# A change to a kernel

A Trainium2 kernel in raw Bass. Each change is traced through the code before it is run; then its result is given, and at the end why.

## The reference

~~~python
import numpy as np
import jax
import jax.numpy as jnp
def _softmax(x, axis=-1):
    return jax.nn.softmax(x, axis=axis)
def _gelu(x):
    return jax.nn.gelu(x, approximate=True)
def _silu(x):
    return jax.nn.silu(x)
def _sigmoid(x):
    return jax.nn.sigmoid(x)
def _layernorm(x, axis=-1, eps=1e-05):
    m = jnp.mean(x, axis=axis, keepdims=True)
    v = jnp.var(x, axis=axis, keepdims=True)
    return (x - m) / jnp.sqrt(v + eps)
def _scatter_add(tgt, idx, src, axis=0):
    return tgt.at[idx].add(src)
def _segment_sum(src, seg, n):
    return jax.ops.segment_sum(src, seg, n)
kernel_name = 'mk_rec_standalone_d1_rec_r8_cd14e1'
def setup_inputs(seed: int=0):
    np.random.seed(seed)
    _w = jnp.asarray
    def _rec_inputs():
        import jax
        import jax.numpy as jnp
        _rk = jax.random.key(seed)
        r_F = -7.10856e-05 + 0.999911 * jax.random.normal(jax.random.fold_in(_rk, 1), (2048, 64, 128), jnp.float32)
        return r_F
    r_F = _rec_inputs()
    def _L0_rec_setup():
        import jax, jax.numpy as jnp
        import numpy as np
        B, NF, D = (1024, 64, 128)
        key = jax.random.key(seed)
        k1, k2, k3, k4 = jax.random.split(key, 4)
        F = jax.random.normal(k1, (B, NF, D), dtype=jnp.float32)
        W = jax.random.normal(k2, (NF, NF, D), dtype=jnp.float32) * 0.05
        K_w = jax.random.normal(k3, (D, D), dtype=jnp.float32) * (1.0 / np.sqrt(D))
        Q_w = jax.random.normal(k4, (D, D), dtype=jnp.float32) * (1.0 / np.sqrt(D))
        return {'F': F, 'W': W, 'K_w': K_w, 'Q_w': Q_w}
    _L0_rec_all = _L0_rec_setup()
    _L0_rec_in = {k: v for k, v in _L0_rec_all.items() if k in ('W', 'K_w', 'Q_w')}
    del _L0_rec_all
    return {'r_F': r_F, 'L0_rec_W': _L0_rec_in['W'], 'L0_rec_K_w': _L0_rec_in['K_w'], 'L0_rec_Q_w': _L0_rec_in['Q_w']}
def reference(r_F, L0_rec_W, L0_rec_K_w, L0_rec_Q_w):
    import jax
    import jax.numpy as jnp
    def _L0_rec_ref(F, W, K_w, Q_w):
        import jax, jax.numpy as jnp
        import numpy as np
        B, NF, D = (1024, 64, 128)
        Kf = jnp.einsum('bjd,ed->bje', F, K_w)
        S = jnp.einsum('bid,bjd->bij', F, Kf)
        out = jnp.einsum('bij,ijd->bid', S, W)
        out = out + jnp.einsum('bid,ed->bie', F, Q_w)
        return out
    y = _L0_rec_ref(r_F, L0_rec_W, L0_rec_K_w, L0_rec_Q_w)
    return y
_drawn_inputs = setup_inputs
def setup_inputs(seed=0):
    import zlib
    import numpy as np
    out = dict(_drawn_inputs(seed))
    spreads = {}
    factors = {}
    for name, (base, spread) in spreads.items():
        noise = np.random.default_rng([zlib.crc32(name.encode()), seed]).standard_normal(out[name].shape)
        drawn = base * np.exp(spread * noise) if base else spread * noise
        out[name] = jnp.asarray(drawn.astype(out[name].dtype))
    for name, factor in factors.items():
        out[name] = (out[name] * factor).astype(out[name].dtype)
    return out
~~~

## The kernel

This version passes the check below.

~~~python
from contextlib import ExitStack
import concourse.bass as bass
from concourse import mybir
F32 = mybir.dt.float32
F32R = mybir.dt.float32r
ALU = mybir.AluOpType
COPY = mybir.ActivationFunctionType.Copy
P = 128
D = 128
N = 64
B = 2048
TILES = B // P
UNITS = 8
UB = P // UNITS
TOK = UB * N
KP = UB // 2
HALF = N // 2
IR = HALF // UNITS
BANK = 512
CK = BANK // (2 * N)
CHUNKS = UNITS * TOK // BANK
FIRST = 4
PIECES = FIRST * TOK // BANK
PAIRS = UNITS // 2
RING = 6
SPLIT = 3
OBUF = 4
WARM = 8
BOTH = [v for v in range(FIRST, TILES * UNITS) if v in (4, 5) or v >= UNITS and v % UNITS in (0, 4, 6)]
def build(nc, f_0, f_t, k_t, q_t, w, out):
    with ExitStack() as ctx:
        def sbuf(name, shape, dt=F32):
            return ctx.enter_context(nc.sbuf_tensor(name, shape, dt))
        def psum(name, shape):
            return ctx.enter_context(nc.psum_tensor(name, shape, F32))
        def sem(name):
            return ctx.enter_context(nc.semaphore(name))
        f_ring = sbuf("f_ring", [D, RING, 2, KP, 2, N])
        f_hi = sbuf("f_hi", [D, SPLIT, TOK], F32R)
        f_lo = sbuf("f_lo", [D, SPLIT, TOK], F32R)
        kf = sbuf("kf", [D, UNITS, KP, 2, N])
        s_t = sbuf("s_t", [P, HALF, P])
        w_sb = sbuf("w_sb", [P, HALF, D])
        q_out = sbuf("q_out", [D, 2, N, P])
        o_sb = sbuf("o_sb", [D, OBUF, 2, IR * P])
        k_raw = sbuf("k_raw", [D, D])
        q_raw = sbuf("q_raw", [D, D])
        k_hi = sbuf("k_hi", [D, D], F32R)
        k_lo = sbuf("k_lo", [D, D], F32R)
        q_hi = sbuf("q_hi", [D, D], F32R)
        q_lo = sbuf("q_lo", [D, D], F32R)
        zeros = sbuf("zeros", [D, BANK], F32R)
        ps = psum("ps", [P, 8, BANK])
        f_half = [sem(f"f_half{n}") for n in range(4)]
        f_first = [sem(f"f_first{n}") for n in range(PIECES)]
        f_in = [sem(f"f_in{n}") for n in range(RING)]
        k_in, q_in, w_in = sem("k_in"), sem("q_in"), sem("w_in")
        o_stored = [sem(f"o_stored{n}") for n in range(OBUF)]
        zeros_done = sem("zeros_done")
        khi_done, klo_done = sem("khi_done"), sem("klo_done")
        qhi_done, qlo_done = sem("qhi_done"), sem("qlo_done")
        fhi_first, fhi_dve, flo_first = sem("fhi_first"), sem("fhi_dve"), sem("flo_first")
        fhi_done, flo_done = sem("fhi_done"), sem("flo_done")
        k_done, kf_copied = sem("k_done"), sem("kf_copied")
        q_done, q_copied = sem("q_done"), sem("q_copied")
        s_done, s_copied, s_copied_act = sem("s_done"), sem("s_copied"), sem("s_copied_act")
        o_done, out_done = sem("o_done"), sem("out_done")
        def wait(eng, semaphore, count):
            if count > 0:
                eng.wait_ge(semaphore, count)
        def f_cols(c):
            return f_ring[:, c // 4, c // 2 % 2, c % 2 * CK:(c % 2 + 1) * CK, :, :].rearrange("d k h i -> d (k h i)")
        def f_half_cols(h):
            return f_ring[:, 0, 0, h * (CK // 2):(h + 1) * (CK // 2), :, :].rearrange("d k h i -> d (k h i)")
        def half_cols(h):
            return slice(h * (BANK // 2), (h + 1) * (BANK // 2))
        def piece_cols(c):
            return slice(c % 2 * BANK, (c % 2 + 1) * BANK)
        def f_unit(v):
            return f_ring[:, v // 2 % RING, v % 2, :, :, :].rearrange("d k h i -> d (k h i)")
        def f_loads(v):
            return v // 2 // RING + (1 if v // 2 % RING >= 2 else 0)
        def scores_of(p):
            return ps[:, 2 * p:2 * p + 2, :].rearrange("p e (k s m) -> p s m (e k)", k=KP, s=2)
        def same_cols(p):
            return slice(2 * p * KP, 2 * (p + 1) * KP)
        def cross_cols(p):
            return slice(N + 2 * p * KP, N + 2 * (p + 1) * KP)
        lower, upper = slice(0, N), slice(N, P)
        block = ctx.enter_context(nc.Block())
        @block.sync
        def _(sp):
            def load_half(h):
                sp.dma_start(f_half_cols(h), f_0[h // 2, :, half_cols(h % 2)]).then_inc(f_half[h], 16)
            def load_first(c):
                sp.dma_start(f_cols(c), f_0[c, :, :]).then_inc(f_first[c], 16)
            def load_f(p):
                sp.dma_start(f_ring[:, p % RING, :, :, :, :].rearrange("d u k h i -> d (u k h i)"),
                             f_t[p, :, :]).then_inc(f_in[p % RING], 16)
            def load_next(t, j):
                p = t * PAIRS + j + RING
                if p < TILES * PAIRS:
                    sp.wait_ge(s_done, t * UNITS + 2 * j + 2)
                    load_f(p)
            def store(t, k):
                n = t * UNITS + k
                sp.wait_ge(out_done, n + 1)
                sp.dma_start(out[t, k, :, :],
                             o_sb[:, n % OBUF, :, :].rearrange("d s n -> d (s n)")).then_inc(o_stored[n % OBUF], 16)
            load_half(0)
            load_half(2)
            load_half(3)
            for c in range(2, PIECES):
                load_first(c)
            for p in range(2, RING):
                load_f(p)
            sp.dma_start(w_sb[:, :, :].rearrange("j m d -> j (m d)"), w).then_inc(w_in, 16)
            for t in range(TILES):
                if t >= 1:
                    for k in range(4, 7):
                        store(t - 1, k)
                load_next(t, 0)
                if t >= 1:
                    store(t - 1, 7)
                for j in range(1, PAIRS):
                    load_next(t, j)
                for k in range(4):
                    store(t, k)
            for k in range(4, UNITS):
                store(TILES - 1, k)
            for n in range(OBUF):
                sp.wait_ge(o_stored[n], 16 * (TILES * UNITS // OBUF))
        @block.scalar
        def _(act):
            def split_half(h):
                act.wait_ge(f_half[h], 16)
                nc.scalar.activation(f_hi[:, 0, half_cols(h)], f_half_cols(h), COPY).then_inc(fhi_first, 1)
            def split_first(c):
                act.wait_ge(f_first[c], 16)
                wait(act, q_done, 2 * (c // 2 - SPLIT) + 2)
                nc.scalar.activation(f_hi[:, c // 2 % SPLIT, piece_cols(c)], f_cols(c), COPY).then_inc(fhi_first, 1)
            def split_f(v):
                if v >= TILES * UNITS:
                    return
                act.wait_ge(f_in[v // 2 % RING], 16 * f_loads(v))
                act.wait_ge(q_done, 2 * (v - SPLIT) + 2)
                nc.scalar.activation(f_hi[:, v % SPLIT, :], f_unit(v), COPY).then_inc(fhi_done, 1)
            def copy_kf(t, c):
                act.wait_ge(k_done, t * CHUNKS + c + 1)
                nc.scalar.activation(kf[:, c // 2, c % 2 * CK:(c % 2 + 1) * CK, :, :].rearrange("d k h i -> d (k h i)"),
                                     ps[:, 2 * c % 8, :], COPY).then_inc(kf_copied, 1)
            def copy_q(t, c):
                act.wait_ge(q_done, t * CHUNKS + c + 1)
                if c == 0:
                    wait(act, out_done, (t - 1) * UNITS)
                at = c * CK
                nc.scalar.activation(
                    q_out[:, t % 2, :, :].rearrange("d i (h b) -> d i h b", h=2)[:, :, :, at:at + CK],
                    ps[:, (2 * c + 1) % 8, :].rearrange("d (k h i) -> d i h k", k=CK, h=2),
                    COPY).then_inc(q_copied, 1)
            def copy_s(t, p):
                act.wait_ge(s_done, t * UNITS + 2 * p + 2)
                src, same, cross = scores_of(p), same_cols(p), cross_cols(p)
                nc.scalar.activation(s_t[:, :, same], src[:, 0, :, :], COPY)
                nc.scalar.activation(s_t[upper, :, cross], src[lower, 1, :, :], COPY)
                nc.scalar.activation(s_t[lower, :, cross], src[upper, 1, :, :], COPY).then_inc(s_copied_act, 1)
            act.dma_start(k_raw[:, :], k_t).then_inc(k_in, 16)
            act.dma_start(f_half_cols(1), f_0[0, :, half_cols(1)]).then_inc(f_half[1], 16)
            act.dma_start(q_raw[:, :], q_t).then_inc(q_in, 16)
            act.wait_ge(k_in, 16)
            nc.scalar.activation(k_hi[:, :], k_raw[:, :], COPY).then_inc(khi_done, 1)
            split_half(0)
            split_half(1)
            act.wait_ge(q_in, 16)
            nc.scalar.activation(q_hi[:, :], q_raw[:, :], COPY).then_inc(qhi_done, 1)
            split_half(2)
            split_half(3)
            copy_kf(0, 0)
            copy_q(0, 0)
            split_first(3)
            copy_kf(0, 1)
            copy_q(0, 1)
            copy_kf(0, 2)
            split_first(5)
            copy_q(0, 2)
            copy_kf(0, 3)
            copy_q(0, 3)
            split_first(7)
            for c in range(4, CHUNKS):
                copy_kf(0, c)
                copy_q(0, c)
                if c == 7:
                    split_f(6)
                if c == 9:
                    split_f(7)
                if c == 13:
                    split_f(9)
            split_f(10)
            for t in range(1, TILES):
                copy_s(t - 1, 1)
                copy_s(t - 1, 3)
                for c in range(CHUNKS):
                    copy_kf(t, c)
                    copy_q(t, c)
                    if c % 4 == 1:
                        split_f(t * UNITS + 3 + c // 2)
                split_f((t + 1) * UNITS + 2)
            copy_s(TILES - 1, 1)
            copy_s(TILES - 1, 3)
        @block.vector
        def _(dve):
            def low_half(h):
                dve.wait_ge(fhi_first, h + 1)
                nc.vector.tensor_tensor(f_lo[:, 0, half_cols(h)], f_half_cols(h), f_hi[:, 0, half_cols(h)].bitcast(F32),
                                        ALU.subtract).then_inc(flo_first, 1)
            def low_piece(c):
                slot, cols = c // 2 % SPLIT, piece_cols(c)
                nc.vector.tensor_tensor(f_lo[:, slot, cols], f_cols(c), f_hi[:, slot, cols].bitcast(F32),
                                        ALU.subtract).then_inc(flo_first, 1)
            def low_first(c):
                dve.wait_ge(fhi_first, (c + 7) // 2)
                low_piece(c)
            def both_first(c):
                dve.wait_ge(f_first[c], 16)
                wait(dve, q_done, 2 * (c // 2 - SPLIT) + 2)
                nc.vector.tensor_copy(f_hi[:, c // 2 % SPLIT, piece_cols(c)], f_cols(c)).then_inc(fhi_dve, 1)
                dve.wait_ge(fhi_dve, c // 2)
                low_piece(c)
            def low_unit(v):
                nc.vector.tensor_tensor(f_lo[:, v % SPLIT, :], f_unit(v), f_hi[:, v % SPLIT, :].bitcast(F32),
                                        ALU.subtract).then_inc(flo_done, 1)
            def low_f(v):
                if v >= TILES * UNITS:
                    return
                dve.wait_ge(fhi_done, sum(1 for x in range(FIRST, v + 1) if x not in BOTH))
                low_unit(v)
            def both_f(v):
                if v >= TILES * UNITS:
                    return
                dve.wait_ge(f_in[v // 2 % RING], 16 * f_loads(v))
                dve.wait_ge(q_done, 2 * (v - SPLIT) + 2)
                nc.vector.tensor_copy(f_hi[:, v % SPLIT, :], f_unit(v)).then_inc(fhi_dve, 1)
                dve.wait_ge(fhi_dve, 3 + sum(1 for x in BOTH if x <= v))
                low_unit(v)
            def copy_s(t, p):
                dve.wait_ge(s_done, t * UNITS + 2 * p + 2)
                src, same, cross = scores_of(p), same_cols(p), cross_cols(p)
                nc.vector.tensor_copy(s_t[:, :, same], src[:, 0, :, :])
                nc.vector.tensor_copy(s_t[upper, :, cross], src[lower, 1, :, :])
                nc.vector.tensor_copy(s_t[lower, :, cross], src[upper, 1, :, :]).then_inc(s_copied, 1)
            def sum_out(t, k):
                n = t * UNITS + k
                dve.wait_ge(o_done, n + 1)
                if k == 0:
                    dve.wait_ge(q_copied, (t + 1) * CHUNKS)
                wait(dve, o_stored[n % OBUF], n // OBUF * 16)
                bank = 2 * k % 8
                nc.vector.tensor_tensor(
                    o_sb[:, n % OBUF, :, :], ps[:, bank:bank + 2, :],
                    q_out[:, t % 2, :, :].rearrange("d (s m) b -> d s (m b)", s=2)[:, :, k * IR * P:(k + 1) * IR * P],
                    ALU.add).then_inc(out_done, 1)
            def sum_last(half, k):
                n = (TILES - 1) * UNITS + half * 4 + k
                dve.wait_ge(o_done, n + 1)
                if half == 0 and k == 0:
                    dve.wait_ge(q_copied, TILES * CHUNKS)
                dve.wait_ge(o_stored[n % OBUF], n // OBUF * 16)
                bank = 2 * k % 8
                nc.vector.tensor_tensor(
                    o_sb[:, n % OBUF, :, :].rearrange("d s (x b) -> d s x b", b=KP * 4),
                    ps[:, bank:bank + 2, :].rearrange("d s (x b) -> d s x b", b=KP * 4),
                    q_out[:, (TILES - 1) % 2, :, :].rearrange("d (s m) (h b) -> d s (m h) b", s=2, h=2)[
                        :, :, k * 4 * IR:(k + 1) * 4 * IR, half * KP * 4:(half + 1) * KP * 4],
                    ALU.add).then_inc(out_done, 1)
            nc.vector.memset(zeros[:, :].bitcast(F32), 0.0).then_inc(zeros_done, 1)
            dve.wait_ge(khi_done, 1)
            nc.vector.tensor_tensor(k_lo[:, :], k_raw[:, :], k_hi[:, :].bitcast(F32),
                                    ALU.subtract).then_inc(klo_done, 1)
            low_half(0)
            low_half(1)
            dve.wait_ge(qhi_done, 1)
            nc.vector.tensor_tensor(q_lo[:, :], q_raw[:, :], q_hi[:, :].bitcast(F32),
                                    ALU.subtract).then_inc(qlo_done, 1)
            low_half(2)
            low_half(3)
            for c in range(2, PIECES, 2):
                both_first(c)
                low_first(c + 1)
            both_f(4)
            both_f(5)
            low_f(6)
            low_f(7)
            both_f(8)
            low_f(9)
            for t in range(TILES):
                v = (t + 1) * UNITS
                copy_s(t, 0)
                low_f(v + 2)
                copy_s(t, 2)
                low_f(v + 3)
                both_f(v + 4)
                low_f(v + 5)
                both_f(v + 6)
                low_f(v + 7)
                both_f(v + 8)
                low_f(v + 9)
                if t < TILES - 1:
                    for k in range(UNITS):
                        sum_out(t, k)
            for half in range(2):
                for k in range(4):
                    sum_last(half, k)
        @block.tensor
        def _(pe):
            def three(dst, w_hi, w_lo, hi, lo):
                nc.tensor.matmul(dst, w_hi[:, :], hi, start=True, stop=False)
                nc.tensor.matmul(dst, w_hi[:, :], lo, start=False, stop=False)
                return nc.tensor.matmul(dst, w_lo[:, :], hi, start=False, stop=True)
            def k_product(c):
                three(ps[:, 2 * c % 8, :], k_hi, k_lo, f_hi[:, c // 2 % SPLIT, piece_cols(c)],
                      f_lo[:, c // 2 % SPLIT, piece_cols(c)]).then_inc(k_done, 1)
            def q_product(c):
                three(ps[:, (2 * c + 1) % 8, :], q_hi, q_lo, f_hi[:, c // 2 % SPLIT, piece_cols(c)],
                      f_lo[:, c // 2 % SPLIT, piece_cols(c)]).then_inc(q_done, 1)
            def k_halves(c):
                for h in range(2):
                    pe.wait_ge(flo_first, 2 * c + h + 1)
                    ins = three(ps[:, 2 * c, half_cols(h)], k_hi, k_lo, f_hi[:, 0, half_cols(2 * c + h)],
                                f_lo[:, 0, half_cols(2 * c + h)])
                ins.then_inc(k_done, 1)
            def project(t):
                for c in range(CHUNKS):
                    n = t * CHUNKS + c
                    if n < 2:
                        k_halves(n)
                        if n == 0:
                            pe.wait_ge(qlo_done, 1)
                        q_product(n)
                        continue
                    if n < PIECES:
                        pe.wait_ge(flo_first, n + 3)
                    elif n % 2 == 0:
                        pe.wait_ge(flo_done, n // 2 - FIRST + 1)
                    if c >= 4:
                        pe.wait_ge(kf_copied, n - 3)
                    elif t >= 1:
                        pe.wait_ge(s_copied_act if c % 2 else s_copied, (t - 1) * 2 + c // 2 + 1)
                    k_product(n)
                    if c >= 4:
                        pe.wait_ge(q_copied, n - 3)
                    q_product(n)
            def scores(t, e):
                v = t * UNITS + e
                for k in range(KP):
                    for h in range(2):
                        rows = f_ring[:, v // 2 % RING, v % 2, k, h, :].rearrange("d (s m) -> d s m", s=2)
                        if h:
                            rows = rows[:, ::-1, :]
                        ins = nc.tensor.matmul(ps[h * N:(h + 1) * N, e, k * N:(k + 1) * N],
                                               kf[:, e, k, h, :], rows, start=True, stop=True)
                ins.then_inc(s_done, 1)
            def scores_tile(t):
                for e in range(UNITS):
                    if t == 0:
                        pe.wait_ge(kf_copied, max(2 * e + 2, 13 + e // 2))
                        if e % 2:
                            pe.wait_ge(q_copied, 13 + e // 2)
                    elif e % 2 == 0:
                        pe.wait_ge(out_done, (t - 1) * UNITS + 5 + e // 2)
                    scores(t, e)
            def row_block(t, k):
                bank = 2 * k % 8
                for x in range(IR):
                    m = k * IR + x
                    for s in range(2):
                        half = slice(s * N, (s + 1) * N)
                        cols = s_t[half, m, :].rearrange("p (h b) -> p h b", h=2)
                        if s:
                            cols = cols[:, ::-1, :]
                        ins = nc.tensor.matmul(ps[:, bank + s, x * P:(x + 1) * P], w_sb[half, m, :], cols,
                                               start=True, stop=True)
                ins.then_inc(o_done, 1)
            def rows_tile(t):
                if t == 0:
                    pe.wait_ge(w_in, 16)
                for k in range(UNITS):
                    if k < 4:
                        pe.wait_ge(kf_copied, (t + 1) * CHUNKS + 13 + k)
                        pe.wait_ge(q_copied, (t + 1) * CHUNKS + 13 + k)
                    else:
                        pe.wait_ge(out_done, t * UNITS + k - 3)
                    row_block(t, k)
            def rows_last(part):
                t = TILES - 1
                for k in range(4):
                    if part == 0:
                        pe.wait_ge(s_copied_act if k % 2 else s_copied, t * 2 + k // 2 + 1)
                        if k == 0:
                            pe.wait_ge(s_copied_act, t * 2 + 1)
                    else:
                        pe.wait_ge(out_done, t * UNITS + k + 1)
                    bank = 2 * k % 8
                    for x in range(2 * IR):
                        m = k * 2 * IR + x
                        for s in range(2):
                            half = slice(s * N, (s + 1) * N)
                            cols = s_t[half, m, :].rearrange("p (h b) -> p h b", h=2)[
                                :, :, part * KP * 4:(part + 1) * KP * 4]
                            if s:
                                cols = cols[:, ::-1, :]
                            ins = nc.tensor.matmul(ps[:, bank + s, x * N:(x + 1) * N], w_sb[half, m, :], cols,
                                                   start=True, stop=True)
                    ins.then_inc(o_done, 1)
            pe.wait_ge(zeros_done, 1)
            for n in range(WARM):
                nc.tensor.matmul(ps[:, 0, :], zeros[:, :P], zeros[:, :], start=True, stop=True)
            pe.wait_ge(klo_done, 1)
            project(0)
            for t in range(TILES):
                scores_tile(t)
                if t < TILES - 1:
                    project(t + 1)
                    rows_tile(t)
            for part in range(2):
                rows_last(part)
def kernel(r_F, L0_rec_W, L0_rec_K_w, L0_rec_Q_w):
    import numpy as np
    import concourse.bacc as bacc
    from concourse.bass_utils import run_bass_kernel_spmd
    f = np.asarray(r_F).reshape(B // (2 * UB), 2 * TOK, D)
    arrays = {
        "f_0": np.ascontiguousarray(f[:2].reshape(PIECES, BANK, D).transpose(0, 2, 1)),
        "f_t": np.ascontiguousarray(f.transpose(0, 2, 1)),
        "k_t": np.ascontiguousarray(np.asarray(L0_rec_K_w).T),
        "q_t": np.ascontiguousarray(np.asarray(L0_rec_Q_w).T),
        "w": np.ascontiguousarray(np.asarray(L0_rec_W).reshape(2, HALF, N, D).transpose(0, 2, 1, 3)).reshape(P, HALF * D),
    }
    nc = bacc.Bacc("TRN2", target_bir_lowering=False, num_devices=1, dynamic_dma_scratch_size=1024)
    args = [nc.dram_tensor(n, a.shape, F32, kind="ExternalInput").ap() for n, a in arrays.items()]
    out = nc.dram_tensor("out", (TILES, UNITS, D, 2 * IR * P), F32, kind="ExternalOutput").ap()
    build(nc, *args, out)
    r = run_bass_kernel_spmd(nc, [arrays], core_ids=[0])
    o = np.asarray(r.results[0]["out"])
    o_most = o[:-1].reshape(TILES - 1, UNITS, D, 2, IR, 2, N).transpose(0, 6, 5, 3, 1, 4, 2).reshape(-1, N, D)
    o_last = o[-1].reshape(2, 4, D, 2, 2 * IR, 2, N // 2).transpose(0, 6, 5, 3, 1, 4, 2).reshape(-1, N, D)
    return np.ascontiguousarray(np.concatenate([o_most, o_last]))
~~~

## The check

Each version is built for the chip and then run in the instruction-level simulator with its race detector on. The run must end, and the outputs must be finite and agree with the reference within bounds. A version can fail by a data race, a semaphore race, a deadlock, NaN or inf, wrong values, a read of memory that it has not written, or a refusal by the build. The simulator fills memory that was never written with NaN and refuses most reads of bytes that still belong to an earlier tile.

## Change 1, to the kernel above

~~~diff
--- before.py
+++ after.py
@@ -24,7 +24,7 @@
 PAIRS = UNITS // 2
 RING = 6
 SPLIT = 3
-OBUF = 4
+OBUF = 5
 WARM = 8
 BOTH = [v for v in range(FIRST, TILES * UNITS) if v in (4, 5) or v >= UNITS and v % UNITS in (0, 4, 6)]
 def build(nc, f_0, f_t, k_t, q_t, w, out):
@@ -43,13 +43,12 @@
         w_sb = sbuf("w_sb", [P, HALF, D])
         q_out = sbuf("q_out", [D, 2, N, P])
         o_sb = sbuf("o_sb", [D, OBUF, 2, IR * P])
-        k_raw = sbuf("k_raw", [D, D])
-        q_raw = sbuf("q_raw", [D, D])
+        k_raw, q_raw = s_t[:, 0, :], s_t[:, 1, :]
         k_hi = sbuf("k_hi", [D, D], F32R)
         k_lo = sbuf("k_lo", [D, D], F32R)
         q_hi = sbuf("q_hi", [D, D], F32R)
         q_lo = sbuf("q_lo", [D, D], F32R)
-        zeros = sbuf("zeros", [D, BANK], F32R)
+        zeros = f_hi[:, 2, 0:BANK]
         ps = psum("ps", [P, 8, BANK])
         f_half = [sem(f"f_half{n}") for n in range(4)]
         f_first = [sem(f"f_first{n}") for n in range(PIECES)]
@@ -64,7 +63,7 @@
         k_done, kf_copied = sem("k_done"), sem("kf_copied")
         q_done, q_copied = sem("q_done"), sem("q_copied")
         s_done, s_copied, s_copied_act = sem("s_done"), sem("s_copied"), sem("s_copied_act")
-        o_done, out_done = sem("o_done"), sem("out_done")
+        o_done, out_done, out_half = sem("o_done"), sem("out_done"), sem("out_half")
         def wait(eng, semaphore, count):
             if count > 0:
                 eng.wait_ge(semaphore, count)
@@ -86,6 +85,12 @@
             return slice(2 * p * KP, 2 * (p + 1) * KP)
         def cross_cols(p):
             return slice(N + 2 * p * KP, N + 2 * (p + 1) * KP)
+        def scores_of_unit(e):
+            return ps[:, e, :].rearrange("p (k s m) -> p s m k", k=KP, s=2)
+        def same_unit(e):
+            return slice(e * KP, (e + 1) * KP)
+        def cross_unit(e):
+            return slice(N + e * KP, N + (e + 1) * KP)
         lower, upper = slice(0, N), slice(N, P)
         block = ctx.enter_context(nc.Block())
         @block.sync
@@ -100,7 +105,11 @@
             def load_next(t, j):
                 p = t * PAIRS + j + RING
                 if p < TILES * PAIRS:
-                    sp.wait_ge(s_done, t * UNITS + 2 * j + 2)
+                    if j == 0:
+                        sp.wait_ge(s_done, t * UNITS + 7)
+                    else:
+                        sp.wait_ge(s_done, t * UNITS + 2 * j + 2)
+                        sp.wait_ge(k_done, (t + 1) * CHUNKS + 4 * j - 2)
                     load_f(p)
             def store(t, k):
                 n = t * UNITS + k
@@ -117,19 +126,24 @@
             sp.dma_start(w_sb[:, :, :].rearrange("j m d -> j (m d)"), w).then_inc(w_in, 16)
             for t in range(TILES):
                 if t >= 1:
-                    for k in range(4, 7):
+                    for k in range(4, UNITS):
                         store(t - 1, k)
-                load_next(t, 0)
-                if t >= 1:
-                    store(t - 1, 7)
-                for j in range(1, PAIRS):
+                for j in range(PAIRS):
                     load_next(t, j)
-                for k in range(4):
-                    store(t, k)
-            for k in range(4, UNITS):
-                store(TILES - 1, k)
+                if t < TILES - 1:
+                    for k in range(4):
+                        store(t, k)
+            t = TILES - 1
+            slot = t * UNITS % OBUF
+            sp.wait_ge(out_half, 1)
+            sp.dma_start(out[t, 0, :, 0:IR * P], o_sb[:, slot, 0, :]).then_inc(o_stored[slot], 16)
+            sp.wait_ge(out_done, t * UNITS + 1)
+            sp.dma_start(out[t, 0, :, IR * P:2 * IR * P], o_sb[:, slot, 1, :]).then_inc(o_stored[slot], 16)
+            for k in range(1, UNITS):
+                store(t, k)
             for n in range(OBUF):
-                sp.wait_ge(o_stored[n], 16 * (TILES * UNITS // OBUF))
+                uses = len(range(n, TILES * UNITS, OBUF)) + (1 if n == slot else 0)
+                sp.wait_ge(o_stored[n], 16 * uses)
         @block.scalar
         def _(act):
             def split_half(h):
@@ -164,15 +178,15 @@
                 nc.scalar.activation(s_t[:, :, same], src[:, 0, :, :], COPY)
                 nc.scalar.activation(s_t[upper, :, cross], src[lower, 1, :, :], COPY)
                 nc.scalar.activation(s_t[lower, :, cross], src[upper, 1, :, :], COPY).then_inc(s_copied_act, 1)
-            act.dma_start(k_raw[:, :], k_t).then_inc(k_in, 16)
+            act.dma_start(k_raw, k_t).then_inc(k_in, 16)
             act.dma_start(f_half_cols(1), f_0[0, :, half_cols(1)]).then_inc(f_half[1], 16)
-            act.dma_start(q_raw[:, :], q_t).then_inc(q_in, 16)
+            act.dma_start(q_raw, q_t).then_inc(q_in, 16)
             act.wait_ge(k_in, 16)
-            nc.scalar.activation(k_hi[:, :], k_raw[:, :], COPY).then_inc(khi_done, 1)
+            nc.scalar.activation(k_hi[:, :], k_raw, COPY).then_inc(khi_done, 1)
             split_half(0)
             split_half(1)
             act.wait_ge(q_in, 16)
-            nc.scalar.activation(q_hi[:, :], q_raw[:, :], COPY).then_inc(qhi_done, 1)
+            nc.scalar.activation(q_hi[:, :], q_raw, COPY).then_inc(qhi_done, 1)
             split_half(2)
             split_half(3)
             copy_kf(0, 0)
@@ -205,8 +219,14 @@
                     if c % 4 == 1:
                         split_f(t * UNITS + 3 + c // 2)
                 split_f((t + 1) * UNITS + 2)
-            copy_s(TILES - 1, 1)
-            copy_s(TILES - 1, 3)
+            t, e = TILES - 1, UNITS - 1
+            copy_s(t, 1)
+            copy_s(t, 2)
+            act.wait_ge(s_done, t * UNITS + e + 1)
+            src, same, cross = scores_of_unit(e), same_unit(e), cross_unit(e)
+            nc.scalar.activation(s_t[:, :, same], src[:, 0, :, :], COPY)
+            nc.scalar.activation(s_t[upper, :, cross], src[lower, 1, :, :], COPY)
+            nc.scalar.activation(s_t[lower, :, cross], src[upper, 1, :, :], COPY).then_inc(s_copied_act, 1)
         @block.vector
         def _(dve):
             def low_half(h):
@@ -223,6 +243,8 @@
             def both_first(c):
                 dve.wait_ge(f_first[c], 16)
                 wait(dve, q_done, 2 * (c // 2 - SPLIT) + 2)
+                if c == 4:
+                    dve.wait_ge(k_done, 1)
                 nc.vector.tensor_copy(f_hi[:, c // 2 % SPLIT, piece_cols(c)], f_cols(c)).then_inc(fhi_dve, 1)
                 dve.wait_ge(fhi_dve, c // 2)
                 low_piece(c)
@@ -253,33 +275,28 @@
                 dve.wait_ge(o_done, n + 1)
                 if k == 0:
                     dve.wait_ge(q_copied, (t + 1) * CHUNKS)
-                wait(dve, o_stored[n % OBUF], n // OBUF * 16)
+                again = 1 if n - OBUF == (TILES - 1) * UNITS else 0
+                wait(dve, o_stored[n % OBUF], (n // OBUF + again) * 16)
                 bank = 2 * k % 8
                 nc.vector.tensor_tensor(
                     o_sb[:, n % OBUF, :, :], ps[:, bank:bank + 2, :],
                     q_out[:, t % 2, :, :].rearrange("d (s m) b -> d s (m b)", s=2)[:, :, k * IR * P:(k + 1) * IR * P],
                     ALU.add).then_inc(out_done, 1)
-            def sum_last(half, k):
-                n = (TILES - 1) * UNITS + half * 4 + k
-                dve.wait_ge(o_done, n + 1)
-                if half == 0 and k == 0:
-                    dve.wait_ge(q_copied, TILES * CHUNKS)
-                dve.wait_ge(o_stored[n % OBUF], n // OBUF * 16)
-                bank = 2 * k % 8
-                nc.vector.tensor_tensor(
-                    o_sb[:, n % OBUF, :, :].rearrange("d s (x b) -> d s x b", b=KP * 4),
-                    ps[:, bank:bank + 2, :].rearrange("d s (x b) -> d s x b", b=KP * 4),
-                    q_out[:, (TILES - 1) % 2, :, :].rearrange("d (s m) (h b) -> d s (m h) b", s=2, h=2)[
-                        :, :, k * 4 * IR:(k + 1) * 4 * IR, half * KP * 4:(half + 1) * KP * 4],
-                    ALU.add).then_inc(out_done, 1)
-            nc.vector.memset(zeros[:, :].bitcast(F32), 0.0).then_inc(zeros_done, 1)
+            def half_sum(k, half):
+                t, bank = TILES - 1, 2 * k % 8
+                n = t * UNITS + k
+                return nc.vector.tensor_tensor(
+                    o_sb[:, n % OBUF, half, :], ps[:, bank + half, :],
+                    q_out[:, t % 2, half * HALF + k * IR:half * HALF + (k + 1) * IR, :].rearrange("d m b -> d (m b)"),
+                    ALU.add)
+            nc.vector.memset(zeros.bitcast(F32), 0.0).then_inc(zeros_done, 1)
             dve.wait_ge(khi_done, 1)
-            nc.vector.tensor_tensor(k_lo[:, :], k_raw[:, :], k_hi[:, :].bitcast(F32),
+            nc.vector.tensor_tensor(k_lo[:, :], k_raw, k_hi[:, :].bitcast(F32),
                                     ALU.subtract).then_inc(klo_done, 1)
             low_half(0)
             low_half(1)
             dve.wait_ge(qhi_done, 1)
-            nc.vector.tensor_tensor(q_lo[:, :], q_raw[:, :], q_hi[:, :].bitcast(F32),
+            nc.vector.tensor_tensor(q_lo[:, :], q_raw, q_hi[:, :].bitcast(F32),
                                     ALU.subtract).then_inc(qlo_done, 1)
             low_half(2)
             low_half(3)
@@ -292,7 +309,7 @@
             low_f(7)
             both_f(8)
             low_f(9)
-            for t in range(TILES):
+            for t in range(TILES - 1):
                 v = (t + 1) * UNITS
                 copy_s(t, 0)
                 low_f(v + 2)
@@ -304,12 +321,24 @@
                 low_f(v + 7)
                 both_f(v + 8)
                 low_f(v + 9)
-                if t < TILES - 1:
-                    for k in range(UNITS):
-                        sum_out(t, k)
-            for half in range(2):
-                for k in range(4):
-                    sum_last(half, k)
+                for k in range(UNITS):
+                    sum_out(t, k)
+            t = TILES - 1
+            copy_s(t, 0)
+            e = UNITS - 2
+            dve.wait_ge(s_done, t * UNITS + e + 1)
+            src, same, cross = scores_of_unit(e), same_unit(e), cross_unit(e)
+            nc.vector.tensor_copy(s_t[:, :, same], src[:, 0, :, :])
+            nc.vector.tensor_copy(s_t[upper, :, cross], src[lower, 1, :, :])
+            nc.vector.tensor_copy(s_t[lower, :, cross], src[upper, 1, :, :]).then_inc(s_copied, 1)
+            n = t * UNITS
+            dve.wait_ge(o_done, n + 1)
+            dve.wait_ge(q_copied, TILES * CHUNKS)
+            dve.wait_ge(o_stored[n % OBUF], n // OBUF * 16)
+            half_sum(0, 0).then_inc(out_half, 1)
+            half_sum(0, 1).then_inc(out_done, 1)
+            for k in range(1, UNITS):
+                sum_out(t, k)
         @block.tensor
         def _(pe):
             def three(dst, w_hi, w_lo, hi, lo):
@@ -383,46 +412,26 @@
             def rows_tile(t):
                 if t == 0:
                     pe.wait_ge(w_in, 16)
+                if t == TILES - 1:
+                    pe.wait_ge(s_copied, 2 * t + 2)
+                    pe.wait_ge(s_copied_act, 2 * t + 3)
                 for k in range(UNITS):
-                    if k < 4:
+                    if k >= 4:
+                        pe.wait_ge(out_done, t * UNITS + k - 3)
+                    elif t < TILES - 1:
                         pe.wait_ge(kf_copied, (t + 1) * CHUNKS + 13 + k)
                         pe.wait_ge(q_copied, (t + 1) * CHUNKS + 13 + k)
-                    else:
-                        pe.wait_ge(out_done, t * UNITS + k - 3)
                     row_block(t, k)
-            def rows_last(part):
-                t = TILES - 1
-                for k in range(4):
-                    if part == 0:
-                        pe.wait_ge(s_copied_act if k % 2 else s_copied, t * 2 + k // 2 + 1)
-                        if k == 0:
-                            pe.wait_ge(s_copied_act, t * 2 + 1)
-                    else:
-                        pe.wait_ge(out_done, t * UNITS + k + 1)
-                    bank = 2 * k % 8
-                    for x in range(2 * IR):
-                        m = k * 2 * IR + x
-                        for s in range(2):
-                            half = slice(s * N, (s + 1) * N)
-                            cols = s_t[half, m, :].rearrange("p (h b) -> p h b", h=2)[
-                                :, :, part * KP * 4:(part + 1) * KP * 4]
-                            if s:
-                                cols = cols[:, ::-1, :]
-                            ins = nc.tensor.matmul(ps[:, bank + s, x * N:(x + 1) * N], w_sb[half, m, :], cols,
-                                                   start=True, stop=True)
-                    ins.then_inc(o_done, 1)
             pe.wait_ge(zeros_done, 1)
             for n in range(WARM):
-                nc.tensor.matmul(ps[:, 0, :], zeros[:, :P], zeros[:, :], start=True, stop=True)
+                nc.tensor.matmul(ps[:, 0, :], zeros[:, 0:P], zeros, start=True, stop=True)
             pe.wait_ge(klo_done, 1)
             project(0)
             for t in range(TILES):
                 scores_tile(t)
                 if t < TILES - 1:
                     project(t + 1)
-                    rows_tile(t)
-            for part in range(2):
-                rows_last(part)
+                rows_tile(t)
 def kernel(r_F, L0_rec_W, L0_rec_K_w, L0_rec_Q_w):
     import numpy as np
     import concourse.bacc as bacc
@@ -440,7 +449,5 @@
     out = nc.dram_tensor("out", (TILES, UNITS, D, 2 * IR * P), F32, kind="ExternalOutput").ap()
     build(nc, *args, out)
     r = run_bass_kernel_spmd(nc, [arrays], core_ids=[0])
-    o = np.asarray(r.results[0]["out"])
-    o_most = o[:-1].reshape(TILES - 1, UNITS, D, 2, IR, 2, N).transpose(0, 6, 5, 3, 1, 4, 2).reshape(-1, N, D)
-    o_last = o[-1].reshape(2, 4, D, 2, 2 * IR, 2, N // 2).transpose(0, 6, 5, 3, 1, 4, 2).reshape(-1, N, D)
-    return np.ascontiguousarray(np.concatenate([o_most, o_last]))
+    o = np.asarray(r.results[0]["out"]).reshape(TILES, UNITS, D, 2, IR, 2, N)
+    return np.ascontiguousarray(o.transpose(0, 6, 5, 3, 1, 4, 2)).reshape(B, N, D)
~~~

### Trace

1. The diff in order.
- `OBUF` 4 to 5: `o_sb`, the `o_stored` list, every `n % OBUF`.
- `k_raw, q_raw` become rows 0 and 1 of `s_t`; `zeros` becomes `f_hi[:, 2, 0:BANK]`.
- New semaphore `out_half`; new helpers `scores_of_unit`, `same_unit`, `cross_unit`.
- `load_next`: j=0 waits `s_done` at t*8+7; the others add a `k_done` wait.
- Store order changes; unit 120 is stored by two DMAs; the final waits are recounted.
- ScalarE tail: pairs 1 and 2, then unit 7 alone.
- `both_first(4)` gains a `k_done` wait.
- `sum_out` gains `again`; `sum_last` is replaced by `half_sum` plus `sum_out`; the VectorE tail copies pair 0 and unit 6.
- `rows_last` goes, `rows_tile` serves t=15; host unpacking becomes uniform.

2. Space, bytes per partition. `f_ring` 49152, `f_hi` and `f_lo` 12288 each, `kf` 32768, `s_t` 16384, `w_sb` 16384, `q_out` 65536, `o_sb` 5*2*512*4 = 20480, four split weights 2048. The sum is 227328. The Trainium skill's SBUF page gives 224 KiB = 229376; less the 1024 of scratch requested, 228352 remain. It fits with 1024 over.

3. Are the raw weights overwritten while needed? The DMAs write `s_t` rows 0 and 1. ScalarE reads them after `k_in` and `q_in`; VectorE after `khi_done` and `qhi_done`. The first score copies write `s_t` after `s_done`. PE reaches `scores(0, 0)` only past `pe.wait_ge(klo_done, 1)` and `pe.wait_ge(qlo_done, 1)`, so both subtractions are complete. VectorE's own score copy also follows both ScalarE reads through khi/qhi. Each view is one contiguous 128-float row per partition. Tile 0's copies then write columns 0..63 and 64..127 of all 32 rows before `rows_tile(0)`, so no raw weight survives.

4. Is `zeros` safe in slot 2? VectorE memsets it, PE waits `zeros_done`, then eight warm matmuls read columns 0..511. First later writer of those columns: c=4, `4 // 2 % 3 = 2`, `piece_cols(4)` = 0..511, in `both_first(4)`. Its `q_done` wait has count 0 and vanishes, but the new `dve.wait_ge(k_done, 1)` stands before the copy. `k_done` comes from the last matmul of `k_halves(0)`, after the warm ones; the skill's TensorE page says matmuls complete in program order. ScalarE's `split_first(5)` writes columns 512..1023, disjoint. `k_halves(0)` needs klo and two `flo_first` counts, all issued earlier by VectorE, so the wait cannot cycle. Bitcast and F32R operand types match the former tensor.

5. `load_next` overwrites pair t*4+j. For j=0 the required score count would be t*8+2; t*8+7 is stronger. For j=1,2,3 the `s_done` term remains. Can the `k_done` term cycle? At t=0: j=1 waits 18, j=2 waits 22, j=3 waits 26. Chunk 17 (the 18th) belongs to unit 8 in pair 4, already loaded. Chunk 21 is unit 10, pair 5, loaded. Chunk 25 is unit 12, pair 6, loaded by j=0. At t=7, j=1 waits 130, unit 64, pair 32, loaded at t=6 j=2; j=2 waits 134, unit 66, pair 33, from t=6 j=3; j=3 waits 138, unit 68, pair 34, from t=7 j=0. No load waits on itself. At t=14 only pairs 62 and 63 are loaded; at t=15 none.

6. Moving `store(t-1, 7)` before `load_next(t, 0)`: it needs `out_done` 8t, the sum after `rows_tile(t-1)`. VectorE reaches those sums after `low_f` of unit 8t+9, pair 4t+4, loaded by `load_next(t-1, 2)`. SP issues that before the stores of t-1. ScalarE's `split_f` of 8t+10 uses load j=3 of t-1, also earlier. PE needs no load of tile t to finish rows of t-1. No cycle.

7. Slot reuse with five buffers. n=5 waits `o_stored[0]` at 16, the store of n=0, which SP issues in tile 0. n=63 waits slot 3 at 12*16; uses 3..58 are 12. n=120 waits slot 0 at 24*16; uses 0..115 are 24. Unit 120 then adds 32. For n=125, `again` is 1, so the wait is 26*16 = 416 = 384+32: neither DMA alone can meet it, and the next increment, store 125, follows that sum. Final wait for slot 0: 26 uses plus 1, 27*16. Slots 1 and 2 have 26 uses, 3 and 4 have 25, matching `len(range(...))`.

8. Split store: `out_half` follows half 0's sum; `out_done` 121 follows half 1's. The halves of slot 0 are disjoint, so VectorE writing half 1 under the first DMA touches other bytes. Later stores of tile 15 wait 122..128. The loop skips tile 15's stores, so none is duplicated.

9. Last copies. Pairs 0 (VectorE), 1 and 2 (ScalarE), unit 6 (VectorE, columns 48..55), unit 7 (ScalarE, 56..63), with cross at 64 more, cover everything. Views are [rows, 32, 8] on both sides; a bank is k*64+s*32+m, as `scores` writes it. Waits 127 and 128 are exact. PE writing bank 7 beside VectorE reading bank 6 is two banks; ScalarE reads 7 only after 128.

10. `rows_tile(15)`: `s_copied` 32 = 30+2, `s_copied_act` 33 = 30+3, both reachable and covering every copy. Could k=0..3 overwrite unread scores? All eight banks were read under those counts. k=4 writes banks 0,1 after `out_done` 121, which follows both halves in VectorE's order; k=7 waits 124. The removed `q_copied` wait reappears as `TILES * CHUNKS` = 256.

11. Values: `half_sum` takes `q_out` rows half*32+k*4..+3, 512 floats, matching four m blocks of 128. `row_block` orders columns h,b as for earlier tiles. The host shape (16,8,128,2,4,2,64) with the old `o_most` transpose suits tile 15 too.

12. Forecast: no fault found. The riskiest access is the overwrite of the warm-up operand in `f_hi` slot 2, closed by `dve.wait_ge(k_done, 1)`; next is unit 125's reuse of a twice-stored slot, closed by `again`. A small doubt remains in the 1024-byte space margin.

Verdict before the run: it passes the check (chance of passing: 93 in 100).

### Result

The version passed the check. It also gave the right result on a Trainium2 chip.

## Why change 1 passed

A near version was refused by the build:

~~~text
AssertionError: ran out of SBUF while allocating tensor q_lo (dt.float32r[128, 128]); need 512B, have 352B (base=228992, top=229344)
  line 453, in kernel: build(nc, *args, out)
  line 53, in build: q_lo = sbuf("q_lo", [D, D], F32R)
  line 35, in sbuf: return ctx.enter_context(nc.sbuf_tensor(name, shape, dt))
~~~

From that version to this one (the hunks that bear on the fault; 5 others are left out):

~~~diff
--- before.py
+++ after.py
@@ -46,11 +44,10 @@
         q_out = sbuf("q_out", [D, 2, N, P])
         o_sb = sbuf("o_sb", [D, OBUF, 2, IR * P])
-        k_raw = sbuf("k_raw", [D, D])
-        q_raw = sbuf("q_raw", [D, D])
+        k_raw, q_raw = s_t[:, 0, :], s_t[:, 1, :]
         k_hi = sbuf("k_hi", [D, D], F32R)
         k_lo = sbuf("k_lo", [D, D], F32R)
         q_hi = sbuf("q_hi", [D, D], F32R)
         q_lo = sbuf("q_lo", [D, D], F32R)
-        zeros = kf[:, UNITS - 1, :, :, :].rearrange("d k h i -> d (k h i)")[:, 0:BANK].bitcast(F32R)
+        zeros = f_hi[:, 2, 0:BANK]
         ps = psum("ps", [P, 8, BANK])
         f_half = [sem(f"f_half{n}") for n in range(4)]
@@ -182,13 +179,13 @@
                 nc.scalar.activation(s_t[upper, :, cross], src[lower, 1, :, :], COPY)
                 nc.scalar.activation(s_t[lower, :, cross], src[upper, 1, :, :], COPY).then_inc(s_copied_act, 1)
-            act.dma_start(k_raw[:, :], k_t).then_inc(k_in, 16)
+            act.dma_start(k_raw, k_t).then_inc(k_in, 16)
             act.dma_start(f_half_cols(1), f_0[0, :, half_cols(1)]).then_inc(f_half[1], 16)
-            act.dma_start(q_raw[:, :], q_t).then_inc(q_in, 16)
+            act.dma_start(q_raw, q_t).then_inc(q_in, 16)
             act.wait_ge(k_in, 16)
-            nc.scalar.activation(k_hi[:, :], k_raw[:, :], COPY).then_inc(khi_done, 1)
+            nc.scalar.activation(k_hi[:, :], k_raw, COPY).then_inc(khi_done, 1)
             split_half(0)
             split_half(1)
             act.wait_ge(q_in, 16)
-            nc.scalar.activation(q_hi[:, :], q_raw[:, :], COPY).then_inc(qhi_done, 1)
+            nc.scalar.activation(q_hi[:, :], q_raw, COPY).then_inc(qhi_done, 1)
             split_half(2)
             split_half(3)
@@ -246,4 +244,6 @@
                 dve.wait_ge(f_first[c], 16)
                 wait(dve, q_done, 2 * (c // 2 - SPLIT) + 2)
+                if c == 4:
+                    dve.wait_ge(k_done, 1)
                 nc.vector.tensor_copy(f_hi[:, c // 2 % SPLIT, piece_cols(c)], f_cols(c)).then_inc(fhi_dve, 1)
                 dve.wait_ge(fhi_dve, c // 2)
@@ -292,10 +292,10 @@
             nc.vector.memset(zeros.bitcast(F32), 0.0).then_inc(zeros_done, 1)
             dve.wait_ge(khi_done, 1)
-            nc.vector.tensor_tensor(k_lo[:, :], k_raw[:, :], k_hi[:, :].bitcast(F32),
+            nc.vector.tensor_tensor(k_lo[:, :], k_raw, k_hi[:, :].bitcast(F32),
                                     ALU.subtract).then_inc(klo_done, 1)
             low_half(0)
             low_half(1)
             dve.wait_ge(qhi_done, 1)
-            nc.vector.tensor_tensor(q_lo[:, :], q_raw[:, :], q_hi[:, :].bitcast(F32),
+            nc.vector.tensor_tensor(q_lo[:, :], q_raw, q_hi[:, :].bitcast(F32),
                                     ALU.subtract).then_inc(qlo_done, 1)
             low_half(2)
~~~

The tightest place is SBUF space, since `OBUF = 5` adds 4096 bytes per partition. The named buffers take 227328 bytes: 225280 up to `o_sb`, then four split weights of 512 each.

The near version's message pins the limit. It still had `k_raw = sbuf("k_raw", [D, D])` and `q_raw` as buffers of their own, 1024 bytes together. At `q_lo` it stood at base 228992, with 225280 + 1024 + 1536 = 227840 allocated, so 1152 bytes lie outside the named tensors. The top was 229344: 352 left, 512 needed, short by 160.

The line `k_raw, q_raw = s_t[:, 0, :], s_t[:, 1, :]` removes those 1024 bytes. `q_lo` then ends at 228480, with 864 free. `zeros` cost nothing in either version, as a view of `kf` before and of `f_hi` now. The limit comes from the message.

The aliases stay ordered. The first writes of scores into `s_t` follow `s_done`, and PE passes `klo_done` and `qlo_done` before any score. The warm-up operand in `f_hi` slot 2 is first overwritten by `both_first(4)`, after `dve.wait_ge(k_done, 1)`. The skill's TensorE page says matmuls complete in program order, so the warm matmuls are over. A version without that wait is not run.

The trace in hindsight. The forecast was right. Step 2 decided space, steps 3 and 4 the aliases, and step 7 the reuse of a slot stored twice. Step 2 is false in "It fits with 1024 over": by the message's base and top, 864 bytes remain, since 1152 bytes, not 1024, are outside the named tensors and the top is 229344, not 229376. Step 12 repeats it as "1024-byte space margin". The result settles that doubt: the build accepted the layout. The recounted `o_stored`, `k_done`, `s_copied` and `s_copied_act` values in steps 5, 7 and 10 hold.

To carry over. When a change grows one buffer near the SBUF limit and aliases others to pay for it, add up the bytes with some slack for what the allocator keeps, then for each alias find the last reader of the old contents and the wait that holds back the first new writer.
